# Broadcasting the last gate row on the TensorEngine, with PSUM banks shared between the fill source and later buffers

A Trainium2 kernel in raw Bass, reviewed for correctness before it was run.

## The reference

~~~python
import numpy as np
import jax
import jax.numpy as jnp
def _softmax(x, axis=-1):
    return jax.nn.softmax(x, axis=axis)
def _gelu(x):
    return jax.nn.gelu(x, approximate=True)
def _silu(x):
    return jax.nn.silu(x)
def _sigmoid(x):
    return jax.nn.sigmoid(x)
def _layernorm(x, axis=-1, eps=1e-05):
    m = jnp.mean(x, axis=axis, keepdims=True)
    v = jnp.var(x, axis=axis, keepdims=True)
    return (x - m) / jnp.sqrt(v + eps)
def _scatter_add(tgt, idx, src, axis=0):
    return tgt.at[idx].add(src)
def _segment_sum(src, seg, n):
    return jax.ops.segment_sum(src, seg, n)
kernel_name = 'mk_rec_standalone_d1_rec_r8_596371'
def setup_inputs(seed: int=0):
    np.random.seed(seed)
    _w = jnp.asarray
    def _rec_inputs():
        import jax
        import jax.numpy as jnp
        _rk = jax.random.key(seed)
        r_state = -0.000928989 + 1.00043 * jax.random.normal(jax.random.fold_in(_rk, 1), (2048, 256), jnp.float32)
        r_token = jax.random.randint(jax.random.fold_in(_rk, 2), (2048,), 49, 31986, jnp.int32)
        return (r_state, r_token)
    r_state, r_token = _rec_inputs()
    def _L0_rec_setup():
        import jax, jax.numpy as jnp
        import numpy as np
        VOCAB = 4000
        HIDDEN = 256
        NLAYERS = 6
        BATCH = 512
        key = jax.random.key(seed)
        k1, k2, k3, k4 = jax.random.split(key, 4)
        state = jax.random.normal(k1, (BATCH, HIDDEN), dtype=jnp.float32)
        token = jax.random.randint(k2, (BATCH,), 0, VOCAB, dtype=jnp.int32)
        ih = jax.random.normal(k3, (NLAYERS, VOCAB, HIDDEN), dtype=jnp.float32) * 0.02
        hh = jax.random.normal(k4, (NLAYERS, HIDDEN, HIDDEN), dtype=jnp.float32) * 0.02
        return {'state': state, 'token': token, 'ih': ih, 'hh': hh}
    _L0_rec_all = _L0_rec_setup()
    _L0_rec_in = {k: v for k, v in _L0_rec_all.items() if k in ('ih', 'hh')}
    del _L0_rec_all
    return {'r_state': r_state, 'r_token': r_token, 'L0_rec_ih': _L0_rec_in['ih'], 'L0_rec_hh': _L0_rec_in['hh']}
def reference(r_state, r_token, L0_rec_ih, L0_rec_hh):
    import jax
    import jax.numpy as jnp
    def _L0_rec_ref(state, token, ih, hh):
        import jax, jax.numpy as jnp
        import numpy as np
        VOCAB = 4000
        HIDDEN = 256
        NLAYERS = 6
        BATCH = 512
        n_layers = ih.shape[0]
        for i in range(n_layers):
            gate = ih[i][token]
            state = jnp.tanh(state + jnp.matmul(state, hh[i]) * gate)
        return state
    y = _L0_rec_ref(r_state, r_token, L0_rec_ih, L0_rec_hh)
    return y
_drawn_inputs = setup_inputs
def setup_inputs(seed=0):
    import zlib
    import numpy as np
    out = dict(_drawn_inputs(seed))
    spreads = {}
    factors = {'L0_rec_ih': 3.854, 'L0_rec_hh': 3.835}
    for name, (base, spread) in spreads.items():
        noise = np.random.default_rng([zlib.crc32(name.encode()), seed]).standard_normal(out[name].shape)
        drawn = base * np.exp(spread * noise) if base else spread * noise
        out[name] = jnp.asarray(drawn.astype(out[name].dtype))
    for name, factor in factors.items():
        out[name] = (out[name] * factor).astype(out[name].dtype)
    return out
~~~

## The kernel before

This version passed the check below.

~~~python
import concourse.bass as bass
from concourse import mybir
from contextlib import ExitStack
def gated_recurrence(nc, token, state_cols, state_rows, weights, gate_rows, out):
    fp32, fp16 = mybir.dt.float32, mybir.dt.float16
    i32, u32 = mybir.dt.int32, mybir.dt.uint32
    ALU = mybir.AluOpType
    ACT = mybir.ActivationFunctionType
    P = 128
    ROWS = token.shape[0]
    LAYERS, _, KC, HID = weights.shape
    VOCAB = gate_rows.shape[0] - (P - 1)
    TILES = ROWS // P
    PAIR = 2
    PAIRS = TILES // PAIR
    LAST = LAYERS - 1
    SPLIT = LAYERS - 1
    order = [(l, q) for l in range(LAYERS) for q in range(PAIRS)]
    at = {lq: i for i, lq in enumerate(order)}
    STEPS = len(order)
    END = STEPS - 1
    DMA_PAIRS = (1, 3, 5, 7)
    LAST_TURN = (LAST - 1, PAIRS - 1)
    TURN_LAG = 3
    HEAD_LAG, HEAD_ROWS_LAG = 3, 1
    REST_LAG, REST_ROWS_LAG = 4, 2
    LAST_ON_DVE = (3, 5, 6, 7)
    WHOLE = 3
    ACT_FILLS = {-1: (4, 6, 9, 11), 0: (13,), 1: (15,)}
    DVE_FILLS = {-1: (3, 5, 7, 8, 10, 12), 0: (14,)}
    GROUPS = ((0, 1), (1, SPLIT))
    SUMS_AT = {0: 0, 2: 1, 3: 2, 4: 3, 5: 4}
    TOTALS_AT = {3: 0, 8: 1}
    HEADS_AT = {3: 0, 9: 1, 17: 2, 25: 3, 33: 4}
    RESTS_AT = {4: 0, 10: 1, 18: 2, 26: 3, 34: 4}
    WARM = 9
    TOP = 14
    STATE_SCALE = float(2 ** 15)
    MANTISSA, BIAS = 23, 127
    INDEX_STEPS, SCALE_STEPS = 3, 4
    LOAD_LAG = 3
    PRODUCTS, TURNED, COPIES = 3, 2, 2
    def by_dma(i):
        return order[i][0] < LAST and order[i][1] in DMA_PAIRS and order[i] != LAST_TURN
    def by_pe(i):
        return order[i][0] < LAST and not by_dma(i)
    def on_pool(i):
        layer, q = order[i]
        return layer > 0 and not (layer == LAST and q in LAST_ON_DVE)
    def pe_turns(i):
        return sum(by_pe(n) for n in range(i + 1))
    def dma_turns(i):
        return sum(by_dma(n) for n in range(i + 1))
    def pool_adds(i):
        return sum(on_pool(n) for n in range(i + 1))
    def vector_adds(i):
        return i + 1 - pool_adds(i)
    def landed(l, q):
        return 16 * (l + 1)
    def cuts(i):
        return [slice(j, j + 1) for j in range(PAIR)] if i == END else [slice(0, PAIR)]
    with ExitStack() as ctx:
        def sb(name, shape, dt):
            return ctx.enter_context(nc.sbuf_tensor(name, shape, dt))
        def ps(name, shape, dt):
            return ctx.enter_context(nc.psum_tensor(name, shape, dt))
        def sem(name):
            return ctx.enter_context(nc.semaphore(name))
        state = sb("state", [P, TILES, HID], fp32)
        first_cols = sb("first_cols", [P, PAIRS, KC, PAIR * P], fp32)
        split_cols = sb("split_cols", [P, PAIRS, 2, PAIR, KC, P], fp16)
        split_rows = sb("split_rows", [P, PAIRS, 2, PAIR, HID], fp16)
        gates = sb("gates", [P, TILES, LAYERS, HID], fp32)
        last_row = sb("last_row", [P, LAYERS * HID], fp32)
        sums = sb("sums", [P, PAIRS, PAIR, HID], fp32)
        w_full = sb("w_full", [P, LAYERS, KC * HID], fp32)
        w_head = sb("w_head", [P, SPLIT, KC * HID], fp16)
        w_rest = sb("w_rest", [P, SPLIT, KC * HID], fp16)
        w_abs = sb("w_abs", [P, KC * HID], fp32)
        w_sum = sb("w_sum", [P, SPLIT], fp32)
        w_total = sb("w_total", [P, SPLIT], fp32)
        w_expo = sb("w_expo", [P, SPLIT], i32)
        w_up = sb("w_up", [P, SPLIT], i32)
        w_down = sb("w_down", [P, SPLIT], i32)
        ones = sb("ones", [P, P], fp32)
        ident = sb("ident", [P, P], fp32)
        tok = sb("tok", [P, TILES], i32)
        wrap = sb("wrap", [P, TILES], fp32)
        tok_wrapped = sb("tok_wrapped", [P, TILES], fp32)
        index = sb("index", [P, TILES], u32)
        limit = sb("limit", [P, 1], i32)
        limit_f = sb("limit_f", [P, 1], fp32)
        products = [ps(f"products{n}", [P, PAIR, HID], fp32) for n in range(PRODUCTS)]
        turned = [ps(f"turned{n}", [P, PAIR, KC, P], fp32) for n in range(TURNED)]
        copies = [ps(f"copies{n}", [P, PAIR, HID], fp32) for n in range(COPIES)]
        spare = ps("spare", [P, PAIR, HID], fp32)
        tok_in = sem("tok_in")
        last_in = sem("last_in")
        w_in = [sem(f"w_in{l}") for l in range(LAYERS)]
        cols_in = [sem(f"cols_in{q}") for q in range(PAIRS)]
        rows_in = [sem(f"rows_in{q}") for q in range(PAIRS)]
        gates_in = [sem(f"gates_in{q}") for q in range(PAIRS)]
        act_filled = sem("act_filled")
        vector_filled = sem("vector_filled")
        ident_zero = sem("ident_zero")
        ident_ready = sem("ident_ready")
        limit_ready = sem("limit_ready")
        ones_ready = sem("ones_ready")
        index_steps = sem("index_steps")
        scale_steps = sem("scale_steps")
        w_sum_ready = sem("w_sum_ready")
        total_ready = sem("total_ready")
        w_head_ready = sem("w_head_ready")
        w_rest_ready = sem("w_rest_ready")
        product_ready = sem("product_ready")
        gated_ready = sem("gated_ready")
        vector_added = sem("vector_added")
        pool_added = sem("pool_added")
        state_ready = sem("state_ready")
        turned_ready = sem("turned_ready")
        turned_in = [sem(f"turned_in{q}") for q in range(PAIRS)]
        copy_ready = sem("copy_ready")
        head_ready = sem("head_ready")
        rest_ready = sem("rest_ready")
        head_rows_ready = sem("head_rows_ready")
        rest_rows_ready = sem("rest_rows_ready")
        stored = sem("stored")
        def pair_rows(t, q):
            return t[:, PAIR * q:PAIR * (q + 1), :]
        def product_bank(i, cut):
            return spare if cut.stop - cut.start < PAIR and cut.start > 0 else products[i % PRODUCTS]
        def turned_bank(i):
            return turned[(pe_turns(i) - 1) % TURNED]
        def copy_bank(i):
            return copies[(dma_turns(i) - 1) % COPIES]
        block = ctx.enter_context(nc.Block())
        @block.sync
        def _(sp):
            def load_cols(q):
                sp.dma_start(first_cols[:, q].rearrange("p c r -> p (c r)"),
                             state_cols[q].rearrange("k c r -> k (c r)")).then_inc(cols_in[q], 16)
            def load_rows(q):
                sp.dma_start(pair_rows(state, q), pair_rows(state_rows, q)).then_inc(rows_in[q], 16)
            def load_weights(l):
                sp.dma_start(w_full[:, l], weights[l].rearrange("p c n -> p (c n)")).then_inc(w_in[l], 16)
            sp.dma_start(tok[:, :], token.rearrange("(p t) -> p t", t=TILES)).then_inc(tok_in, 16)
            sp.dma_start(last_row[:, :], gate_rows[VOCAB - 1:]).then_inc(last_in, 16)
            load_cols(0)
            load_weights(0)
            load_cols(1)
            load_rows(0)
            load_cols(2)
            for i in range(STEPS):
                if i + 3 < PAIRS:
                    sp.wait_ge(product_ready, i + 1)
                    load_cols(i + 3)
                    load_rows(i + 1)
                    load_weights(i + 1)
                elif i + 3 == PAIRS:
                    load_rows(i + 1)
                    load_rows(i + 2)
                if i >= LOAD_LAG and by_dma(i - LOAD_LAG):
                    q = order[i - LOAD_LAG][1]
                    sp.wait_ge(rest_rows_ready, dma_turns(i - LOAD_LAG))
                    sp.dma_start_transpose(split_cols[:, q].rearrange("p s j k r -> p (s j k) r"),
                                           split_rows[:, q].rearrange("p s j n -> p (s j n)")).then_inc(turned_in[q], 16)
            out_v = out.rearrange("(p t) h -> p t h", t=TILES)
            stores = 0
            for i in range(STEPS):
                layer, q = order[i]
                if layer == LAST:
                    for n, cut in enumerate(cuts(i)):
                        stores += 1
                        sp.wait_ge(state_ready, i + 1 + n)
                        sp.dma_start(pair_rows(out_v, q)[:, cut], pair_rows(state, q)[:, cut]).then_inc(stored, 16)
            sp.wait_ge(stored, 16 * stores)
        @block.gpsimd
        def _(pool):
            nc.gpsimd.iota(limit[:, :], pattern=[[0, 1]], base=VOCAB - 1, channel_multiplier=1).then_inc(limit_ready, 1)
            nc.gpsimd.memset(ident[:, :], 0.0).then_inc(ident_zero, 1)
            pool.wait_ge(ident_zero, 1)
            nc.gpsimd.affine_select(out=ident[:, :], in_=ident[:, :], compare_op=ALU.not_equal, fill=1.0,
                                    base=0, pattern=[[-1, P]], channel_multiplier=1).then_inc(ident_ready, 1)
            pool.wait_ge(index_steps, INDEX_STEPS)
            by_act = [t for tiles in ACT_FILLS.values() for t in tiles]
            by_vector = [t for tiles in DVE_FILLS.values() for t in tiles]
            for t in range(TILES):
                offset = bass.IndirectOffsetOnAxis(ap=index[:, t:t + 1], axis=0)
                row = gates[:, t].rearrange("p l h -> p (l h)")
                if t < WHOLE:
                    pool.indirect_dma_start(row, None, gate_rows, offset).then_inc(gates_in[t // PAIR], 16)
                    continue
                if t in by_act:
                    pool.wait_ge(act_filled, by_act.index(t) + 1)
                else:
                    pool.wait_ge(vector_filled, by_vector.index(t) + 1)
                pool.indirect_dma_start(row, None, gate_rows, offset, bounds_check=VOCAB - 1,
                                        oob_is_err=False).then_inc(gates_in[t // PAIR], 16)
            for i in range(STEPS):
                if on_pool(i):
                    q = order[i][1]
                    pool.wait_ge(gated_ready, i + 1)
                    nc.gpsimd.tensor_tensor(sums[:, q], sums[:, q], pair_rows(state, q),
                                            ALU.add).then_inc(pool_added, 1)
        @block.tensor
        def _(pe):
            def first_product(q, j, bank):
                for k in range(KC):
                    last = nc.tensor.matmul(bank[:, j, :], first_cols[:, q, k, j * P:(j + 1) * P],
                                            w_full[:, 0, k * HID:(k + 1) * HID],
                                            start=(k == 0), stop=(k == KC - 1))
                return last
            def split_product(l, q, j, bank):
                terms = [(s, w, k) for k in range(KC) for s, w in ((0, w_head), (0, w_rest), (1, w_head))]
                for n, (s, w, k) in enumerate(terms):
                    last = nc.tensor.matmul(bank[:, j, :], split_cols[:, q, s, j, k, :],
                                            w[:, l - 1, k * HID:(k + 1) * HID],
                                            start=(n == 0), stop=(n == len(terms) - 1))
                return last
            def product(i):
                layer, q = order[i]
                if layer == 0:
                    pe.wait_ge(cols_in[q], 16)
                    if i == 0:
                        pe.wait_ge(w_in[0], 16)
                elif by_dma(at[layer - 1, q]):
                    pe.wait_ge(turned_in[q], landed(layer - 1, q))
                else:
                    pe.wait_ge(rest_ready, pe_turns(at[layer - 1, q]))
                if layer > 0 and q == 0:
                    pe.wait_ge(w_rest_ready, layer)
                if i >= PRODUCTS:
                    pe.wait_ge(gated_ready, i + 1 - PRODUCTS)
                for cut in cuts(i):
                    bank = product_bank(i, cut)
                    for j in range(cut.start, cut.stop):
                        last = first_product(q, j, bank) if layer == 0 else split_product(layer, q, j, bank)
                    last.then_inc(product_ready, 1)
            def turn(i):
                q = order[i][1]
                pe.wait_ge(state_ready, i + 1)
                if pe_turns(i) > TURNED:
                    pe.wait_ge(rest_ready, pe_turns(i) - TURNED)
                for j in range(PAIR):
                    for k in range(KC):
                        last = nc.tensor.transpose(turned_bank(i)[:, j, k, :],
                                                   state[:, PAIR * q + j, k * P:(k + 1) * P], ident[:, :])
                last.then_inc(turned_ready, 1)
            def totals(group):
                lo, hi = GROUPS[group]
                pe.wait_ge(w_sum_ready, hi)
                nc.tensor.matmul(spare[:, 0, lo:hi], ones[:, :], w_sum[:, lo:hi],
                                 start=True, stop=True).then_inc(total_ready, 1)
            pe.wait_ge(ones_ready, 1)
            for _ in range(WARM):
                nc.tensor.matmul(spare[:, 0, 0:P], ones[:, :], ones[:, :], start=True, stop=True)
            pe.wait_ge(ident_ready, 1)
            for i in range(STEPS):
                product(i)
                if i in TOTALS_AT:
                    totals(TOTALS_AT[i])
                if i >= TURN_LAG and by_pe(i - TURN_LAG):
                    turn(i - TURN_LAG)
        @block.scalar
        def _(act):
            def fill(t):
                act.wait_ge(last_in, 16)
                nc.scalar.activation(gates[:, t].rearrange("p l h -> p (l h)"), last_row[:, :],
                                     ACT.Copy).then_inc(act_filled, 1)
            def w_sums(l):
                act.wait_ge(w_in[1 + l], 16)
                if l >= 1:
                    act.wait_ge(w_sum_ready, l)
                nc.scalar.activation(w_abs[:, :], w_full[:, 1 + l, :], ACT.Abs,
                                     accum_out=w_sum[:, l:l + 1]).then_inc(w_sum_ready, 1)
            def w_make_head(l):
                act.wait_ge(scale_steps, (1 if l == 0 else 2) * SCALE_STEPS)
                nc.scalar.activation(w_head[:, l, :], w_full[:, 1 + l, :], ACT.Copy,
                                     scale=w_up[:, :].bitcast(fp32)[:, l:l + 1]).then_inc(w_head_ready, 1)
            def make_head(i):
                q = order[i][1]
                act.wait_ge(turned_ready, pe_turns(i))
                nc.scalar.activation(split_cols[:, q, 0], turned_bank(i)[:, :, :, :], ACT.Copy,
                                     scale=STATE_SCALE).then_inc(head_ready, 1)
            def make_head_rows(i):
                q = order[i][1]
                act.wait_ge(copy_ready, dma_turns(i))
                nc.scalar.activation(split_rows[:, q, 0], copy_bank(i)[:, :, :], ACT.Copy,
                                     scale=STATE_SCALE).then_inc(head_rows_ready, 1)
            def new_state(i):
                q = order[i][1]
                if on_pool(i):
                    act.wait_ge(pool_added, pool_adds(i))
                else:
                    act.wait_ge(vector_added, vector_adds(i))
                for n, cut in enumerate(cuts(i)):
                    if n >= 1:
                        act.wait_ge(vector_added, vector_adds(i) + n)
                    nc.scalar.activation(pair_rows(state, q)[:, cut], sums[:, q, cut], ACT.Tanh).then_inc(state_ready, 1)
                if by_dma(i):
                    if dma_turns(i) > COPIES:
                        act.wait_ge(rest_rows_ready, dma_turns(i) - COPIES)
                    nc.scalar.activation(copy_bank(i)[:, :, :], sums[:, q], ACT.Tanh).then_inc(copy_ready, 1)
            for t in ACT_FILLS[-1]:
                fill(t)
            for i in range(STEPS):
                if i >= HEAD_LAG and by_pe(i - HEAD_LAG):
                    make_head(i - HEAD_LAG)
                if i >= HEAD_ROWS_LAG and by_dma(i - HEAD_ROWS_LAG):
                    make_head_rows(i - HEAD_ROWS_LAG)
                new_state(i)
                for t in ACT_FILLS.get(i, ()):
                    fill(t)
                if i in SUMS_AT:
                    w_sums(SUMS_AT[i])
                if i in HEADS_AT:
                    w_make_head(HEADS_AT[i])
        @block.vector
        def _(dve):
            def fill(t):
                dve.wait_ge(last_in, 16)
                nc.vector.tensor_copy(gates[:, t].rearrange("p l h -> p (l h)"),
                                      last_row[:, :]).then_inc(vector_filled, 1)
            def scales(group):
                lo, hi = GROUPS[group]
                done = group * SCALE_STEPS
                dve.wait_ge(total_ready, group + 1)
                nc.vector.tensor_scalar(w_total[:, lo:hi], spare[:, 0, lo:hi], 2.0 ** -90, None,
                                        ALU.max).then_inc(scale_steps, 1)
                dve.wait_ge(scale_steps, done + 1)
                nc.vector.tensor_scalar(w_expo[:, lo:hi], w_total[:, lo:hi].bitcast(i32), 0x7F800000, None,
                                        ALU.bitwise_and).then_inc(scale_steps, 1)
                dve.wait_ge(scale_steps, done + 2)
                nc.vector.tensor_scalar(w_up[:, lo:hi], w_expo[:, lo:hi], -1.0,
                                        float((2 * BIAS + TOP) << MANTISSA),
                                        ALU.mult, ALU.add).then_inc(scale_steps, 1)
                nc.vector.tensor_scalar(w_down[:, lo:hi], w_expo[:, lo:hi], -float((TOP + 15) << MANTISSA), None,
                                        ALU.add).then_inc(scale_steps, 1)
            def w_make_rest(l):
                dve.wait_ge(w_head_ready, l + 1)
                nc.vector.scalar_tensor_tensor(out=w_rest[:, l, :], in0=w_full[:, 1 + l, :],
                                               scalar=w_up[:, :].bitcast(fp32)[:, l:l + 1], in1=w_head[:, l, :],
                                               op0=ALU.mult, op1=ALU.subtract).then_inc(w_rest_ready, 1)
            def gated(i, n, cut):
                layer, q = order[i]
                dve.wait_ge(product_ready, i + 1 + n)
                if layer == 0:
                    dve.wait_ge(gates_in[q], 16 * PAIR)
                product = product_bank(i, cut)[:, cut]
                g = pair_rows(gates, q)[:, cut, layer, :]
                if layer == 0:
                    nc.vector.tensor_tensor(sums[:, q, cut], product, g, ALU.mult).then_inc(gated_ready, 1)
                else:
                    down = w_down[:, :].bitcast(fp32)[:, layer - 1:layer]
                    nc.vector.scalar_tensor_tensor(out=sums[:, q, cut], in0=product, scalar=down, in1=g,
                                                   op0=ALU.mult, op1=ALU.mult).then_inc(gated_ready, 1)
            def add_state(i, n, cut):
                layer, q = order[i]
                dve.wait_ge(gated_ready, i + 1 + n)
                if layer == 0:
                    dve.wait_ge(rows_in[q], 16)
                nc.vector.tensor_tensor(sums[:, q, cut], sums[:, q, cut], pair_rows(state, q)[:, cut],
                                        ALU.add).then_inc(vector_added, 1)
            def make_rest(i):
                q = order[i][1]
                dve.wait_ge(head_ready, pe_turns(i))
                nc.vector.scalar_tensor_tensor(out=split_cols[:, q, 1], in0=turned_bank(i)[:, :, :, :],
                                               scalar=STATE_SCALE, in1=split_cols[:, q, 0], op0=ALU.mult,
                                               op1=ALU.subtract).then_inc(rest_ready, 1)
            def make_rest_rows(i):
                q = order[i][1]
                dve.wait_ge(head_rows_ready, dma_turns(i))
                nc.vector.scalar_tensor_tensor(out=split_rows[:, q, 1], in0=copy_bank(i)[:, :, :], scalar=STATE_SCALE,
                                               in1=split_rows[:, q, 0], op0=ALU.mult,
                                               op1=ALU.subtract).then_inc(rest_rows_ready, 1)
            nc.vector.memset(ones[:, :], 1.0).then_inc(ones_ready, 1)
            dve.wait_ge(limit_ready, 1)
            nc.vector.tensor_copy(limit_f[:, :], limit[:, :]).then_inc(limit_ready, 1)
            dve.wait_ge(tok_in, 16)
            nc.vector.tensor_scalar(wrap[:, :], tok[:, :], 0.0, float(VOCAB), ALU.is_lt,
                                    ALU.mult).then_inc(index_steps, 1)
            dve.wait_ge(index_steps, 1)
            nc.vector.tensor_tensor(tok_wrapped[:, :], tok[:, :], wrap[:, :], ALU.add).then_inc(index_steps, 1)
            dve.wait_ge(index_steps, 2)
            dve.wait_ge(limit_ready, 2)
            nc.vector.tensor_scalar(index[:, :], tok_wrapped[:, :], 0.0, limit_f[:, 0:1], ALU.max,
                                    ALU.min).then_inc(index_steps, 1)
            for t in DVE_FILLS[-1]:
                fill(t)
            for i in range(STEPS):
                for n, cut in enumerate(cuts(i)):
                    gated(i, n, cut)
                    if n == 0 and i >= REST_LAG and by_pe(i - REST_LAG):
                        make_rest(i - REST_LAG)
                    if n == 0 and i >= REST_ROWS_LAG and by_dma(i - REST_ROWS_LAG):
                        make_rest_rows(i - REST_ROWS_LAG)
                    if not on_pool(i):
                        add_state(i, n, cut)
                for t in DVE_FILLS.get(i, ()):
                    fill(t)
                if i in TOTALS_AT:
                    scales(TOTALS_AT[i])
                if i in RESTS_AT:
                    w_make_rest(RESTS_AT[i])
def kernel(**inputs):
    import numpy as _np
    import concourse.bacc as _bacc
    from concourse import mybir as _mybir
    from concourse.bass_utils import run_bass_kernel_spmd as _run
    state = _np.asarray(inputs["r_state"])
    token = _np.asarray(inputs["r_token"])
    ih = _np.asarray(inputs["L0_rec_ih"])
    hh = _np.asarray(inputs["L0_rec_hh"])
    rows, hid = state.shape
    layers, vocab, _ = ih.shape
    tiles, chunks = rows // 128, hid // 128
    gate_rows = ih.transpose(1, 0, 2).reshape(vocab, layers * hid)
    gate_rows = _np.concatenate([gate_rows, _np.repeat(gate_rows[-1:], 127, axis=0)])
    host = {
        "token": token,
        "state_cols": state.reshape(128, tiles // 2, 2, chunks, 128).transpose(1, 4, 3, 2, 0).reshape(
            tiles // 2, 128, chunks, 256),
        "state_rows": state.reshape(128, tiles, hid),
        "weights": hh.reshape(layers, chunks, 128, hid).transpose(0, 2, 1, 3),
        "gate_rows": gate_rows,
    }
    nc = _bacc.Bacc("TRN2", target_bir_lowering=False, num_devices=1)
    arrays, args = {}, []
    for name, a in host.items():
        a = _np.ascontiguousarray(a)
        arrays[f"in_{name}"] = a
        args.append(nc.dram_tensor(f"in_{name}", a.shape, _mybir.dt.from_np(a.dtype), kind="ExternalInput").ap())
    args.append(nc.dram_tensor("out_0", (rows, hid), _mybir.dt.float32, kind="ExternalOutput").ap())
    gated_recurrence(nc, *args)
    r = _run(nc, [arrays], core_ids=[0])
    return r.results[0]["out_0"]
~~~

## The change

The pre-fill of the gate tiles needs the table's last row on all 128 partitions. The earlier version loaded 128 copies from DRAM; this one loads one row into an idle part of `sums`, spreads it with three one-row matmuls against `ones`, and lets VectorE fill straight from PSUM while ScalarE fills from an SBUF copy. The three PSUM banks used for the spread later become the second transpose bank, the second copy bank and `spare`, so the kernel still uses eight banks. The first scale total moves to `copies0`, the fills are rebalanced over the two engines, and the first `scales` call moves one step earlier.

~~~diff
--- before.py
+++ after.py
@@ -24,14 +24,15 @@
     TURN_LAG = 3
     HEAD_LAG, HEAD_ROWS_LAG = 3, 1
     REST_LAG, REST_ROWS_LAG = 4, 2
     LAST_ON_DVE = (3, 5, 6, 7)
-    WHOLE = 3
-    ACT_FILLS = {-1: (4, 6, 9, 11), 0: (13,), 1: (15,)}
-    DVE_FILLS = {-1: (3, 5, 7, 8, 10, 12), 0: (14,)}
+    WHOLE = 2
+    ACT_FILLS = {-1: (2, 4, 6, 8), 0: (10, 12), 1: (14,)}
+    DVE_FILLS = {-1: (3, 5, 7), 0: (9, 11), 1: (13, 15)}
     GROUPS = ((0, 1), (1, SPLIT))
     SUMS_AT = {0: 0, 2: 1, 3: 2, 4: 3, 5: 4}
     TOTALS_AT = {3: 0, 8: 1}
+    SCALES_AT = {2: 0, 8: 1}
     HEADS_AT = {3: 0, 9: 1, 17: 2, 25: 3, 33: 4}
     RESTS_AT = {4: 0, 10: 1, 18: 2, 26: 3, 34: 4}
     WARM = 9
     TOP = 14
@@ -70,10 +71,11 @@
         first_cols = sb("first_cols", [P, PAIRS, KC, PAIR * P], fp32)
         split_cols = sb("split_cols", [P, PAIRS, 2, PAIR, KC, P], fp16)
         split_rows = sb("split_rows", [P, PAIRS, 2, PAIR, HID], fp16)
         gates = sb("gates", [P, TILES, LAYERS, HID], fp32)
-        last_row = sb("last_row", [P, LAYERS * HID], fp32)
+        last_rows = sb("last_rows", [P, LAYERS * HID], fp32)
         sums = sb("sums", [P, PAIRS, PAIR, HID], fp32)
+        last_row = sums[0:1, PAIRS - LAYERS // PAIR:].rearrange("p q j h -> p (q j h)")
         w_full = sb("w_full", [P, LAYERS, KC * HID], fp32)
         w_head = sb("w_head", [P, SPLIT, KC * HID], fp16)
         w_rest = sb("w_rest", [P, SPLIT, KC * HID], fp16)
         w_abs = sb("w_abs", [P, KC * HID], fp32)
@@ -90,13 +92,18 @@
         index = sb("index", [P, TILES], u32)
         limit = sb("limit", [P, 1], i32)
         limit_f = sb("limit_f", [P, 1], fp32)
         products = [ps(f"products{n}", [P, PAIR, HID], fp32) for n in range(PRODUCTS)]
-        turned = [ps(f"turned{n}", [P, PAIR, KC, P], fp32) for n in range(TURNED)]
-        copies = [ps(f"copies{n}", [P, PAIR, HID], fp32) for n in range(COPIES)]
-        spare = ps("spare", [P, PAIR, HID], fp32)
+        turned0 = ps("turned0", [P, PAIR, KC, P], fp32)
+        copies0 = ps("copies0", [P, PAIR, HID], fp32)
+        later = ps("later", [P, 3, PAIR * HID], fp32)
+        turned = [turned0, later[:, 0, :].rearrange("p (j k r) -> p j k r", j=PAIR, k=KC)]
+        copies = [copies0, later[:, 1, :].rearrange("p (j h) -> p j h", j=PAIR)]
+        spare = later[:, 2, :].rearrange("p (j h) -> p j h", j=PAIR)
         tok_in = sem("tok_in")
         last_in = sem("last_in")
+        spread_ready = sem("spread_ready")
+        last_rows_ready = sem("last_rows_ready")
         w_in = [sem(f"w_in{l}") for l in range(LAYERS)]
         cols_in = [sem(f"cols_in{q}") for q in range(PAIRS)]
         rows_in = [sem(f"rows_in{q}") for q in range(PAIRS)]
         gates_in = [sem(f"gates_in{q}") for q in range(PAIRS)]
@@ -130,10 +137,14 @@
         def product_bank(i, cut):
             return spare if cut.stop - cut.start < PAIR and cut.start > 0 else products[i % PRODUCTS]
         def turned_bank(i):
             return turned[(pe_turns(i) - 1) % TURNED]
+        def totals_bank(group):
+            return spare if group > 0 else copies0
         def copy_bank(i):
             return copies[(dma_turns(i) - 1) % COPIES]
+        def all_filled(engine):
+            engine.wait_ge(vector_filled, sum(len(tiles) for tiles in DVE_FILLS.values()))
         block = ctx.enter_context(nc.Block())
         @block.sync
         def _(sp):
             def load_cols(q):
@@ -143,9 +154,9 @@
                 sp.dma_start(pair_rows(state, q), pair_rows(state_rows, q)).then_inc(rows_in[q], 16)
             def load_weights(l):
                 sp.dma_start(w_full[:, l], weights[l].rearrange("p c n -> p (c n)")).then_inc(w_in[l], 16)
             sp.dma_start(tok[:, :], token.rearrange("(p t) -> p t", t=TILES)).then_inc(tok_in, 16)
-            sp.dma_start(last_row[:, :], gate_rows[VOCAB - 1:]).then_inc(last_in, 16)
+            sp.dma_start(last_row, gate_rows[VOCAB - 1:VOCAB]).then_inc(last_in, 16)
             load_cols(0)
             load_weights(0)
             load_cols(1)
             load_rows(0)
@@ -240,21 +251,29 @@
                 q = order[i][1]
                 pe.wait_ge(state_ready, i + 1)
                 if pe_turns(i) > TURNED:
                     pe.wait_ge(rest_ready, pe_turns(i) - TURNED)
+                elif pe_turns(i) == TURNED:
+                    all_filled(pe)
                 for j in range(PAIR):
                     for k in range(KC):
                         last = nc.tensor.transpose(turned_bank(i)[:, j, k, :],
                                                    state[:, PAIR * q + j, k * P:(k + 1) * P], ident[:, :])
                 last.then_inc(turned_ready, 1)
             def totals(group):
                 lo, hi = GROUPS[group]
                 pe.wait_ge(w_sum_ready, hi)
-                nc.tensor.matmul(spare[:, 0, lo:hi], ones[:, :], w_sum[:, lo:hi],
+                if group > 0:
+                    all_filled(pe)
+                nc.tensor.matmul(totals_bank(group)[:, 0, lo:hi], ones[:, :], w_sum[:, lo:hi],
                                  start=True, stop=True).then_inc(total_ready, 1)
             pe.wait_ge(ones_ready, 1)
             for _ in range(WARM):
-                nc.tensor.matmul(spare[:, 0, 0:P], ones[:, :], ones[:, :], start=True, stop=True)
+                nc.tensor.matmul(copies0[:, 0, 0:P], ones[:, :], ones[:, :], start=True, stop=True)
+            pe.wait_ge(last_in, 16)
+            for n in range(3):
+                nc.tensor.matmul(later[:, n, :], ones[0:1, :], last_row[:, n * PAIR * HID:(n + 1) * PAIR * HID],
+                                 start=True, stop=True).then_inc(spread_ready, 1)
             pe.wait_ge(ident_ready, 1)
             for i in range(STEPS):
                 product(i)
                 if i in TOTALS_AT:
@@ -263,10 +282,10 @@
                     turn(i - TURN_LAG)
         @block.scalar
         def _(act):
             def fill(t):
-                act.wait_ge(last_in, 16)
-                nc.scalar.activation(gates[:, t].rearrange("p l h -> p (l h)"), last_row[:, :],
+                act.wait_ge(last_rows_ready, 3)
+                nc.scalar.activation(gates[:, t].rearrange("p l h -> p (l h)"), last_rows[:, :],
                                      ACT.Copy).then_inc(act_filled, 1)
             def w_sums(l):
                 act.wait_ge(w_in[1 + l], 16)
                 if l >= 1:
@@ -299,8 +318,12 @@
                     nc.scalar.activation(pair_rows(state, q)[:, cut], sums[:, q, cut], ACT.Tanh).then_inc(state_ready, 1)
                 if by_dma(i):
                     if dma_turns(i) > COPIES:
                         act.wait_ge(rest_rows_ready, dma_turns(i) - COPIES)
+                    elif dma_turns(i) == COPIES:
+                        all_filled(act)
+                    else:
+                        act.wait_ge(scale_steps, 1)
                     nc.scalar.activation(copy_bank(i)[:, :, :], sums[:, q], ACT.Tanh).then_inc(copy_ready, 1)
             for t in ACT_FILLS[-1]:
                 fill(t)
             for i in range(STEPS):
@@ -317,16 +340,15 @@
                     w_make_head(HEADS_AT[i])
         @block.vector
         def _(dve):
             def fill(t):
-                dve.wait_ge(last_in, 16)
                 nc.vector.tensor_copy(gates[:, t].rearrange("p l h -> p (l h)"),
-                                      last_row[:, :]).then_inc(vector_filled, 1)
+                                      later[:, :, :].rearrange("p b n -> p (b n)")).then_inc(vector_filled, 1)
             def scales(group):
                 lo, hi = GROUPS[group]
                 done = group * SCALE_STEPS
                 dve.wait_ge(total_ready, group + 1)
-                nc.vector.tensor_scalar(w_total[:, lo:hi], spare[:, 0, lo:hi], 2.0 ** -90, None,
+                nc.vector.tensor_scalar(w_total[:, lo:hi], totals_bank(group)[:, 0, lo:hi], 2.0 ** -90, None,
                                         ALU.max).then_inc(scale_steps, 1)
                 dve.wait_ge(scale_steps, done + 1)
                 nc.vector.tensor_scalar(w_expo[:, lo:hi], w_total[:, lo:hi].bitcast(i32), 0x7F800000, None,
                                         ALU.bitwise_and).then_inc(scale_steps, 1)
@@ -384,8 +406,12 @@
             dve.wait_ge(index_steps, 2)
             dve.wait_ge(limit_ready, 2)
             nc.vector.tensor_scalar(index[:, :], tok_wrapped[:, :], 0.0, limit_f[:, 0:1], ALU.max,
                                     ALU.min).then_inc(index_steps, 1)
+            for n in range(3):
+                dve.wait_ge(spread_ready, n + 1)
+                nc.vector.tensor_copy(last_rows[:, n * PAIR * HID:(n + 1) * PAIR * HID],
+                                      later[:, n, :]).then_inc(last_rows_ready, 1)
             for t in DVE_FILLS[-1]:
                 fill(t)
             for i in range(STEPS):
                 for n, cut in enumerate(cuts(i)):
@@ -397,10 +423,10 @@
                     if not on_pool(i):
                         add_state(i, n, cut)
                 for t in DVE_FILLS.get(i, ()):
                     fill(t)
-                if i in TOTALS_AT:
-                    scales(TOTALS_AT[i])
+                if i in SCALES_AT:
+                    scales(SCALES_AT[i])
                 if i in RESTS_AT:
                     w_make_rest(RESTS_AT[i])
 def kernel(**inputs):
     import numpy as _np
~~~

## The check

The check is the build for the chip, then a run in the instruction-level simulator with its race detector on. The run must end, and the outputs must be finite and agree with the reference within bounds. The ways it can end:

A. it passes
B. a data race: two accesses to the same memory (SBUF, PSUM or DRAM) that nothing orders, a PSUM bank conflict among them
C. a semaphore race: a wait that different increments can meet, or an increment or clear that is not ordered with a wait and can change what the wait sees
D. deadlock or hang: instructions wait on each other for ever, whether the build finds the cycle, the simulator stops, or the run times out
E. NaN or inf turns up in an output or on the way
F. wrong values: finite, but they differ from the reference by more than the check allows
G. a read of memory that was never written or still holds another tile's data, or an access out of bounds
H. the build refuses the kernel: no space, an operand or instruction that the hardware rules do not allow, or a check of the builder such as low-precision accumulation
I. the chip stops the program with an error

## The review, before the run

**PSUM space.** Three `products`, `turned0`, `copies0` and a three-bank `later` make eight 2 KiB banks. Each spread matmul writes 512 fp32 into `later[:, n, :]`, exactly one bank. VectorE's 1536-element read spans three banks; the Trainium skill's "Advanced Engine Details and Errata" page allows one instruction to read several banks.

**The row in `sums`.** `sums[0:1, PAIRS - LAYERS // PAIR:]` is pairs 5 to 7, 3·2·256 = 1536 elements, matching `gate_rows[VOCAB - 1:VOCAB]`. PE waits `last_in` 16 before reading. VectorE first overwrites these bytes in `gated(5)`, after it has waited `spread_ready` 1, 2 and 3. Both WAR against PE and WAW against the DMA are closed. SBUF use is unchanged, since `last_rows` replaces a tile of equal size.

**Readers of `later`.**
- VectorE copies bank n after `spread_ready` n+1, so PE and VectorE never share a bank. All VectorE fills come after these waits.
- ScalarE waits `last_rows_ready` 3 against three increments.

**Reuse of `later`.** VectorE makes 3+2+2 = 7 fills, and `all_filled` waits for 7.
- Bank 0 is `turned[1]`, first written by `turn(2)`, where `pe_turns` is 2, so `all_filled(pe)` runs.
- Bank 1 is `copies[1]`, first written by ScalarE at step 3, where `dma_turns` is 2, so `all_filled(act)` runs.
- Bank 2 is `spare`, first written by `totals(1)`, also behind `all_filled(pe)`.
- The three `last_rows` copies also read `later`, but do not increment `vector_filled`. They are covered without relying on VectorE completion order. ScalarE waits `last_rows_ready` 3 itself, and PE reaches these writes through `state_ready` or `w_sum_ready`, both raised by ScalarE after that wait.

**`copies0`.** Warm-up matmuls and `totals(0)` write it in PE order. VectorE's first `scales(0)` instruction reads it. ScalarE's first copy (step 1) waits `scale_steps` 1, raised by that very read. Later uses wait `rest_rows_ready` as before.

**Least trusted: the cycle that this new wait could form.**
- ScalarE step 1 needs `scales(0)`, which VectorE runs at the end of step 2.
- VectorE steps 0 to 2 need products 0 to 2 and tiles 0 to 5. Those tiles are whole or filled in the opening lists, so no later ScalarE fill is needed.
- `scales(0)` needs `total_ready` 1. PE posts it after `product(3)`, which needs `cols_in[3]` and `gated_ready` 1.
- `totals(0)` needs `w_sum_ready` 1. ScalarE posts it at the end of step 0, once `w_in[1]` arrives; SP loads that after `product_ready` 1.
- Nothing in this chain needs ScalarE step 1. At step 3 VectorE would first run `make_rest_rows(1)`, which needs ScalarE step 2; leaving `scales(0)` there would have closed a cycle. `SCALES_AT = {2: 0, 8: 1}` avoids it.
- `turn(0)` follows `totals(0)` in PE, and `make_head(0)` is ScalarE step 3, so the rest unwinds.
- At step 8, `totals(1)` needs five sums, finished by ScalarE step 5, before VectorE's `scales(1)`.

**Fills.** Even tiles 2 to 14 go to ScalarE and odd tiles 3 to 15 to VectorE, in the order that the Pool loop's `index(t) + 1` expects. Tiles 0 and 1 use the padded table without a bounds check. Tile 14 now follows ScalarE's `scale_steps` wait, but `gates_in[7]` is first needed at VectorE step 7.

**Semaphores.** Each new semaphore has one incrementing engine and is never cleared. `scale_steps` gains only an earlier monotone wait.

**Numerics and operands.** The spread is 1.0·x in fp32 with K=1, N=512, `start` and `stop` both set, and a full bank written. `ones[0:1]` and the row both start at partition 0. No unwritten byte is read. The rearranged views keep the shapes of the tensors they replace.

**Final step.** `spare[:, cut]` still holds the second half of step 47, long after `scales(1)`.

Chances: A 87%, B 4%, C 1%, D 3%, E 0.5%, F 1%, G 1%, H 2%, I 0.5%.

Forecast: A

## The result

The version passed the check. It also gave the right result on a Trainium2 chip.

## An earlier try

An earlier version of this change deadlocked:

~~~text
DeadlockException: Deadlock detected!
simulate(): machine quiescent with 10 timeline(s) still parked — deadlock:
  core 0 I-1060: parked on SemWait { wait: SyncWait { sync_type: semaphore, id: 141, ant_name: Some("scale_steps"), wait_mode: sem_ge_imm, wait_value: Some(1), wait_reg: None }, receive_overhead_ns: 8 }
  core 0 I-1062: parked on DeviceAcquire { device: Engine { engine: Activation, component: WAIT_STAGE }, role: OTHER, parts: DeviceParts { mask: 65535, mode: 0 } }
  core 0 I-1064: parked on DeviceAcquire { device: Engine { engine: Activation, component: WAIT_STAGE }, role: OTHER, parts: DeviceParts { mask: 65535, mode: 0 } }
  core 0 I-1066: parked on DeviceAcquire { device: Engine { engine: Activation, component: WAIT_STAGE }, role: OTHER, parts: DeviceParts { mask: 65535, mode: 0 } }
  core 0 I-1068: parked on DeviceAcquire { device: Engine { engine: Activation, component: WAIT_STAGE }, role: OTHER, parts: DeviceParts { mask: 65535, mode: 0 } }
  core 0 I-1342: parked on SemWait { wait: SyncWait { sync_type: semaphore, id: 163, ant_name: Some("head_rows_ready"), wait_mode: sem_ge_imm, wait_value: Some(1), wait_reg: None }, receive_overhead_ns: 7 }
[cut]
~~~

From that version to this one:

~~~diff
--- before.py
+++ after.py
@@ -31,6 +31,7 @@
     GROUPS = ((0, 1), (1, SPLIT))
     SUMS_AT = {0: 0, 2: 1, 3: 2, 4: 3, 5: 4}
     TOTALS_AT = {3: 0, 8: 1}
+    SCALES_AT = {2: 0, 8: 1}
     HEADS_AT = {3: 0, 9: 1, 17: 2, 25: 3, 33: 4}
     RESTS_AT = {4: 0, 10: 1, 18: 2, 26: 3, 34: 4}
     WARM = 9
@@ -423,8 +424,8 @@
                         add_state(i, n, cut)
                 for t in DVE_FILLS.get(i, ()):
                     fill(t)
-                if i in TOTALS_AT:
-                    scales(TOTALS_AT[i])
+                if i in SCALES_AT:
+                    scales(SCALES_AT[i])
                 if i in RESTS_AT:
                     w_make_rest(RESTS_AT[i])
 def kernel(**inputs):
~~~

## Which parts matter

Each of these was run through the same check:

- the change without its part at lines 147 to 244 (from `sp.dma_start(last_row[:, :], gate_rows[VOCAB - 1:]).then_inc(last_in, `) of the kernel before: was refused by the build ("AssertionError: in_.size() = 196608, out.size() = 1536 in_.shape = (128, 1536), out.shape = (1, 1536) /   line 458, in kernel: gated_recurrence(nc, *args) /   line 148, in gated_recurrence: @block.sync")
- the change without its part at lines 252 to 268 (from `nc.tensor.matmul(spare[:, 0, lo:hi], ones[:, :], w_sum[:, lo:hi],`) of the kernel before: was refused by the build ("AssertionError: activation partition size mismatch: AP[0] has 128 partitions, AP[1] has 1 partitions /   line 454, in kernel: gated_recurrence(nc, *args) /   line 277, in gated_recurrence: @block.scalar")
- the change without its part at lines 303 to 323 (from `nc.scalar.activation(copy_bank(i)[:, :, :], sums[:, q], ACT.Tanh).then`) of the kernel before: was refused by the build ("AssertionError: tensor_copy partition size mismatch: AP[0] has 128 partitions, AP[1] has 1 partitions /   line 457, in kernel: gated_recurrence(nc, *args) /   line 337, in gated_recurrence: @block.vector")

## Why

**The cycle around `copies0`.** This place is decided by the earlier try.

`order[1]` is layer 0, pair 1, so `by_dma(1)` holds and `dma_turns(1)` is 1. ScalarE's `new_state(1)` therefore takes the branch `act.wait_ge(scale_steps, 1)` before its Tanh writes `copies0`. The wait is needed because `totals(0)` leaves its sum in `copies0` and the first instruction of `scales(0)` reads it there.

In the earlier try `scales(0)` stood at the end of VectorE's step 3, under `TOTALS_AT`. In code order, VectorE reaches `make_rest_rows(1)` earlier in that same step (`REST_ROWS_LAG` is 2) and waits there for `head_rows_ready` 1. The holder of that increment is `make_head_rows(1)`, which ScalarE runs at step 2, after its step-1 wait for `scale_steps`. Each engine waited for an instruction that the other had placed later.

The tool message shows both ends: a wait for `scale_steps` at 1, with further instructions parked in the Activation wait stage, and a wait for `head_rows_ready` at 1. Only `make_rest_rows` waits on the latter.

The version shown runs `scales(0)` at the end of VectorE's step 2, through `SCALES_AT = {2: 0, 8: 1}`. It now precedes `make_rest_rows(1)`. The difference printed between the two versions is only this table and its use.

**Why step 2 is not too early.** `scales(0)` waits for `total_ready` 1. PE gives it after `product(3)`, which needs `gated_ready` 1, and after `w_sum_ready` 1, which ScalarE gives at the end of step 0. None of these needs VectorE past step 0 or ScalarE's step 1.

**Reuse of `later`.** VectorE fills read all three banks. There are 3 + 2 + 2 = 7, and `all_filled` waits for the sum over `DVE_FILLS`. It guards the first later write of each bank: `turn(2)` on PE, the copy at ScalarE step 3, and `totals(1)`. All seven fills are done by the end of VectorE's step 1, which needs tiles 2 and 3, both filled in the opening lists. With a smaller count no semaphore of the last fills would stand before the transpose, the Tanh or the matmul that overwrites the row. The order would rest on VectorE finishing those fills before a later `gated` or `add_state`, whose `gated_ready` or `vector_added` reaches each writer. That was not run.

**Spreading the row.** VectorE copies bank n after `dve.wait_ge(spread_ready, n + 1)`, so of the banks of `later` PE can then be writing only one with a higher index. Waiting for 1 on every trip would let the two meet in one bank (not run).

**The row inside `sums`.** It lies in pairs 5 to 7. VectorE first writes there in `gated(5)`, after waiting for all three spreads, so the DMA and PE's reads are finished. A view over pairs 0 to 2 would still be ordered by the same waits (not run).

**What the evidence leaves open.** The three runs with a part left out were refused for sizes: a 128-row load into one row, then a one-partition source in a ScalarE fill and in a VectorE fill. They show that the load and both fills have to change with the one-row `last_row`, and say nothing about the waits. The parts left out held the `all_filled` calls and the new `scale_steps` wait, but those builds were refused; no run that reached the simulator lacked `all_filled`, the `scale_steps` wait or a `spread_ready` wait. What these guards order is read from the code; that each is necessary was not tested. That they suffice is supported by the passing run with the race detector on.

## On a chip

A simulator pass leaves open whether VectorE, ScalarE and PE meet in one PSUM bank under the chip's own timing; the Trainium skill's "PSUM — Partial Sum Buffer" page says such a meeting is not arbitrated, raises an error and can spoil data. The run on a Trainium2 chip gave the right result, which agrees with the `spread_ready`, `all_filled` and `scale_steps` waits in the code. Nothing shown covers other timings or repeated runs.

## The review in hindsight

The forecast was right, and the deciding step was the walk through the new `scale_steps` wait. The review wrote: "At step 3 VectorE would first run `make_rest_rows(1)`, which needs ScalarE step 2; leaving `scales(0)` there would have closed a cycle." That is the deadlock of the earlier try, derived from the code alone, and both waits it implies appear in the tool message.

It also checked that the earlier place could be reached, by following `total_ready`, `product(3)` and `w_sum_ready` back to work that does not need ScalarE's step 1.

One gap is small. For `all_filled` the review proved that the count of 7 is right and that the guard stands before each reuse. It did not say outright that the waiting engines cannot block the seventh fill. Its line on VectorE's steps 0 to 2 contains most of what is needed, since the last fills come at the end of step 1.

## What to carry to other kernels

When a buffer is given a second, earlier use, the wait that protects the old data is a new edge between engines. Follow it to the instruction that satisfies it, and list every wait that stands before that instruction in its own engine's program. With software lags, write out the step at which each lagged call runs: in this kernel, one step in the place of `scales(0)` separated a deadlock from a pass. A leave-one-part-out run that the build refuses for shapes tells nothing about the waits in that part.
